# Four-layer image network with selective scans, DFT mixing and attention

A Trainium2 kernel in Tile, and a series of changes to it. Each change is traced through the code, then its result is given.

The kernel runs four images through four layers, each layer passing its result to the next in DRAM. In `layer0`, the generator `before` normalises an image, computes gates and a nine-tap convolution on TensorE, and stores the results in the `z`, `xr` and `xw` scratch buffers. A loop over units `(b, k, c)` of 16 slots each then fetches chunks of these buffers and runs four scan directions, while `before` for the next image is advanced piece by piece through a `Side`. For image 0 the argument `later` calls its function at once; for later images it files the call under a slot number, and `flush` issues it there. Semaphores follow from the order in which the code names reads and writes of a tile, and the slots of a tag are handed on when the earlier tile's accesses are over.

## The inputs

The reference program's inputs, by name, type and shape:

~~~text
x: float32 [4, 64, 64, 128]
L0_conv_in_proj_w: float32 [512, 128]
L0_conv_conv_w: float32 [256, 1, 3, 3]
L0_conv_conv_b: float32 [256]
L0_conv_x_proj_weight: float32 [4, 40, 256]
L0_conv_dt_projs_weight: float32 [4, 256, 8]
L0_conv_dt_projs_bias: float32 [4, 256]
L0_conv_A_logs: float32 [1024, 16]
L0_conv_Ds: float32 [1024]
L0_conv_out_norm_w: float32 [256]
L0_conv_out_norm_b: float32 [256]
L0_conv_out_proj_w: float32 [128, 256]
L1_conv_w1: float32 [128, 128, 16, 2]
L1_conv_w2: float32 [128, 128, 16, 2]
L1_conv_ff_w0: float32 [128, 512]
L1_conv_ff_b0: float32 [512]
L1_conv_ff_w1: float32 [512, 128]
L1_conv_ff_b1: float32 [128]
L1_conv_ln_g: float32 [128]
L1_conv_ln_b: float32 [128]
L2_conv_key_w: float32 [1, 16, 16, 9, 2]
L2_conv_key_skip_w: float32 [1, 16]
L2_conv_key_skip_b: float32 [16]
L2_conv_query_w: float32 [1, 16, 16, 9, 2]
L2_conv_query_skip_w: float32 [1, 16]
L2_conv_query_skip_b: float32 [16]
L2_conv_value_w: float32 [1, 16, 16, 9, 2]
L2_conv_value_skip_w: float32 [1, 16]
L2_conv_value_skip_b: float32 [16]
L2_conv_proj_w: float32 [16, 1, 32, 17, 2]
L2_conv_proj_skip_w: float32 [16, 1]
L2_conv_proj_skip_b: float32 [1]
L2_conv_norm1_g: float32 [1]
L2_conv_norm1_b: float32 [1]
L2_conv_attn_norm_g: float32 [1]
L2_conv_attn_norm_b: float32 [1]
L2_conv_norm2_g: float32 [1]
L2_conv_norm2_b: float32 [1]
L2_conv_mixer_w1: float32 [1, 1, 32, 17, 2]
L2_conv_mixer_skip_w1: float32 [1, 1]
L2_conv_mixer_skip_b1: float32 [1]
L2_conv_mixer_norm_g1: float32 [1]
L2_conv_mixer_norm_b1: float32 [1]
L2_conv_mixer_w2: float32 [1, 1, 32, 17, 2]
L2_conv_mixer_skip_w2: float32 [1, 1]
L2_conv_mixer_skip_b2: float32 [1]
L2_conv_mixer_norm_g2: float32 [1]
L2_conv_mixer_norm_b2: float32 [1]
L2_conv_mixer_out_g: float32 [1]
L2_conv_mixer_out_b: float32 [1]
L3_conv_qkv_w: float32 [384, 128]
L3_conv_qkv_b: float32 [384]
L3_conv_rpb: float32 [4, 13, 13]
L3_conv_proj_w: float32 [128, 128]
L3_conv_proj_b: float32 [128]
~~~

## The kernel

This version passes the check below. Parts that the changes do not touch are left out, as marked.

~~~python
import itertools
from contextlib import ExitStack
from copy import copy
import numpy as np
import concourse.bass as bass
import concourse.tile as tile
from concourse import mybir
from concourse.masks import make_identity
F32 = mybir.dt.float32
AF = mybir.ActivationFunctionType
ALU = mybir.AluOpType
AX = mybir.AxisListType
PSUM = bass.MemoryType.PSUM
P = 128
Q = 68
NB = 4
NT = 4096
DM = 128
NJ = NT // P
CH = 512
NCH = NT // CH
K4 = 4
WD = 32 * 129 * 16
NS = 16
class Shared:
    def __init__(self, tc, pool, A):
        nc = tc.nc
        self.nc, self.tc = nc, tc
        self.ident = pool.tile([P, P], F32, name="ident")
        make_identity(nc, self.ident)
        self.gmat = pool.tile([P, P], F32, name="gmat")
        nc.sync.dma_start(self.gmat, A["c_gmat"])
        self.eps5 = pool.tile([P, 1], F32, name="eps5")
        nc.vector.memset(self.eps5, 1e-5)
    def rstd(self, pool, var, shape, tag):
        r = pool.tile(shape, F32, name=tag)
        self.nc.scalar.activation(r, var, AF.Sqrt, bias=self.eps5[: shape[0]])
        self.nc.vector.reciprocal(r, r)
        return r
    def group_norm(self, src, psum, small, keep=None, tag="gt"):
        nc = self.nc
        st = small.tile([P, NCH, 6], F32, name="gn_st")
        for c in range(NCH):
            ps = psum.tile([P, CH], F32, name="gn_ps", tag=tag)
            for q in range(4):
                nc.tensor.transpose(ps[:, q * P : (q + 1) * P], src(4 * c + q), self.ident)
            nc.vector.bn_stats(st[:, c, :], ps)
            if keep is not None:
                nc.scalar.copy(keep[:, c * CH : (c + 1) * CH], ps)
        return self.group_scale(st, psum, small, tag)
    def group_scale(self, st, psum, small, tag, rstd=None):
        nc = self.nc
        mv = small.tile([P, 2], F32, name="gn_mv")
        nc.vector.bn_aggr(mv, st)
        gm = psum.tile([P, 1], F32, name="gn_gm", tag=tag)
        nc.tensor.matmul(gm, lhsT=self.gmat, rhs=mv[:, 0:1], start=True, stop=True)
        gms = small.tile([P, 1], F32, name="gn_gms")
        nc.vector.tensor_copy(gms, gm)
        d = small.tile([P, 1], F32, name="gn_d")
        nc.vector.tensor_tensor(d, mv[:, 0:1], gms, ALU.subtract)
        nc.vector.scalar_tensor_tensor(d, d, d, mv[:, 1:2], ALU.mult, ALU.add)
        gv = psum.tile([P, 1], F32, name="gn_gv", tag=tag)
        nc.tensor.matmul(gv, lhsT=self.gmat, rhs=d, start=True, stop=True)
        s = (rstd or self.rstd)(small, gv, [P, 1], "gn_s")
        o = small.tile([P, 1], F32, name="gn_o")
        nc.vector.scalar_tensor_tensor(o, gms, -1.0, s, ALU.mult, ALU.mult)
        return s, o
def layer0(sh, A, x_in, x_out, scr):
    tc, nc = sh.tc, sh.nc
    with ExitStack() as ctx:
        pool = lambda name, bufs, **kw: ctx.enter_context(tc.tile_pool(name=name, bufs=bufs, **kw))
# ... lines 72 to 79 left out
        w_in = wp.tile([P, 4, P], F32, name="w_in")
        nc.sync.dma_start(w_in, A["in_proj"].rearrange("i (m d) -> i m d", d=P))
        cols = wp.tile([P, 14], F32, name="cols")
# ... lines 83 to 86 left out
        conv_nb = wp.tile([P, 2], F32, name="conv_nb")
        nc.vector.tensor_scalar(conv_nb, conv_b, -1.0, None, ALU.mult)
        w_x = wp.tile([P, 2, K4, 48], F32, name="w_x")
        nc.sync.dma_start(w_x, A["x_proj"].rearrange("(s p) k c -> p s k c", p=P))
        w_dt = wp.tile([65, K4, 2 * P], F32, name="w_dt")
# ... lines 92 to 94 left out
        xds = [wp.tile([65, CH], F32, name=f"xd{n}") for n in range(2)]
# ... lines 96 to 98 left out
        def exp_rstd(pool, var, shape, tag):
            r = pool.tile(shape, F32, name=tag)
            nc.scalar.activation(r, var, AF.Ln, bias=sh.eps5[: shape[0]])
            nc.scalar.activation(r, r, AF.Exp, scale=-0.5)
            return r
        w_out = wp.tile([P, 2, P], F32, name="w_out")
        nc.sync.dma_start(w_out, A["out_proj"].rearrange("(s p) o -> p s o", p=P))
        zeros = wp.tile([P, WD // P], F32, name="zeros")
        nc.vector.memset(zeros, 0.0)
        for name in ("W00", "W01", "W10", "W11"):
            for g in range(4):
                nc.sync.dma_start(scr(name)[g].rearrange("(p f) -> p f", p=P), zeros)
        A_neg = wp.tile([P, K4, 2, NS], F32, name="A_neg")
        nc.sync.dma_start(A_neg, A["A_logs"].rearrange("(k s p) n -> p k s n", k=K4, s=2))
        nc.scalar.activation(A_neg, A_neg, AF.Exp)
        nc.vector.tensor_scalar(A_neg, A_neg, -1.0, None, ALU.mult)
        D_sum = wp.tile([P, 2], F32, name="D_sum")
        nc.vector.tensor_reduce(D_sum, Ds.rearrange("p k s -> p s k"), AX.X, ALU.add)
        D_diag = wp.tile([P, 2, P], F32, name="D_diag")
        for s in range(2):
            nc.vector.tensor_scalar(D_diag[:, s, :], sh.ident, D_sum[:, s : s + 1], None, ALU.mult)
        taps = wp.tile([P, 2, 9, P], F32, name="taps")
        nc.sync.dma_start(taps, A["conv_rows"].partition_broadcast(P))
        for s in range(2):
            tap = taps[:, s]
            nc.vector.tensor_tensor(tap, tap, w_in[:, s : s + 1, :].to_broadcast([P, 9, P]), ALU.mult)
        tiles = lambda ap: ap.rearrange("(q p) d -> p q d", p=P)
        def before(b, bank, later):
            st = small.tile([P, NCH, 6], F32, name="gn_st")
            for c in range(NCH):
                yield "l"
                t = tmp.tile([P, 4, DM], F32, name="xs", tag="t2", bufs=4)
                nc.sync.dma_start(t, tiles(x_in(b)[c * CH : (c + 1) * CH, :]))
                yield "m"
                pt = bank("gn_ps")
                for q in range(4):
                    nc.tensor.transpose(pt[:, q * P : (q + 1) * P], t[:, q, :], sh.ident)
                later("dve", lambda c=c, pt=pt: nc.vector.bn_stats(st[:, c, :], pt))
            yield "m"
            s_, o_ = sh.group_scale(st, psm, small, "m", exp_rstd)
            def rows():
                xn = tmp.tile([P, 10, 66], F32, name="xn", bufs=3)
                nc.gpsimd.memset(xn[:, :, 0:66:65], 0.0)
                return xn
            def gates(xn, c):
                for s in range(2):
                    yield "z"
                    zp = bank("zp")
                    nc.tensor.matmul(zp, lhsT=w_in[:, 2 + s, :], rhs=xn[:, 1:9, 1:65], start=True, stop=True)
                    silu(zp, 0.0, 0.0, scr(f"z{b % 3}")[s, :, c * CH : (c + 1) * CH], later, (0, 0, 1))
            xn, ahead = None, rows()
            nc.gpsimd.memset(ahead[:, 0, :], 0.0)
            for c in range(NCH + 1):
                behind, xn = xn, ahead
                if c < NCH:
                    yield "l"
                    t = tmp.tile([P, 4, DM], F32, name="xt", tag="t2", bufs=4)
                    nc.sync.dma_start(t, tiles(x_in(b)[c * CH : (c + 1) * CH, :]))
                    if c < NCH - 1:
                        ahead = rows()
                    else:
                        nc.gpsimd.memset(xn[:, 9, :], 0.0)
                    yield "x"
                    pt = bank("x_ps")
                    for q in range(4):
                        nc.tensor.transpose(pt[:, q * P : (q + 1) * P], t[:, q, :], sh.ident)
                    grid = pt.rearrange("p (h w) -> p h w", w=64)
                    parts = [(xn[:, 1:9, 1:65], grid)]
                    if c > 0:
                        parts.append((behind[:, 9:10, 1:65], grid[:, 0:1]))
                    if c < NCH - 1:
                        parts.append((ahead[:, 0:1, 1:65], grid[:, 7:8]))
                    for dst, src in parts:
                        later("dve", nc.vector.tensor_scalar, dst, src, s_, o_, ALU.mult, ALU.add)
                    if b > 0:
                        yield from gates(xn, c)
                if c == 0:
                    continue
                if b == 0:
                    yield from gates(behind, c - 1)
                for s in range(2):
                    for t in range(9):
                        yield "c"
                        if t == 0:
                            pm = bank("cv")
                        dy, dx = divmod(t, 3)
                        nc.tensor.matmul(
                            pm,
                            lhsT=taps[:, s, t, :],
                            rhs=behind[:, dy : dy + 8, dx : dx + 64],
                            start=(t == 0),
                            stop=(t == 8),
                        )
                    bias = conv_b[:, s : s + 1], conv_nb[:, s : s + 1]
                    xo = silu(pm, *bias, scr(f"xr{b % 2}")[s, :, (c - 1) * CH : c * CH], later, (0, 1, 2))
                    later("act0", by_columns, xo, scr(f"xw{b % 2}")[s], c - 1, slots=4)
        def silu(v, bias, minus, dst, later, wait):
            e = tmp.tile([P, CH], F32, name="e", tag="t2", bufs=4)
            def product():
                nc.vector.scalar_tensor_tensor(e, v, bias, e, ALU.add, ALU.mult)
                nc.sync.dma_start(dst, e)
            later("act0", nc.scalar.activation, e, v, AF.Exp, scale=-1.0, bias=minus)
            later("act1", nc.scalar.activation, e, e, AF.Ln, bias=1.0, slots=1 + wait[0])
            later("act0" if wait[1] else "act2", nc.scalar.activation, e, e, AF.Exp, scale=-1.0, slots=1 + wait[1])
            later("dve", product, slots=1 + wait[2])
            return e
        def by_columns(xo, dst, c):
            xw = tmp.tile([P, 64, 8], F32, name="xw", tag="t2", bufs=4)
            nc.scalar.copy(xw.rearrange("p w h -> p h w"), xo.rearrange("p (h w) -> p h w", w=64))
            nc.sync.dma_start(dst.rearrange("p (w h) -> p w h", h=64)[:, :, 8 * c : 8 * c + 8], xw)
        def after(b, st, later, bands):
            for c in bands:
                yield "l"
                rows = slice(c * CH, (c + 1) * CH)
                y = tmp.tile([P, 4, 2 * P], F32, name="yf", tag="t4", bufs=4)
                nc.sync.dma_start(y, tiles(scr(f"y2{b % 2}")[rows, :]))
                z = tmp.tile([P, 2, CH], F32, name="zf", tag="t4", bufs=4)
                nc.sync.dma_start(z, scr(f"z{b % 3}")[:, :, rows].rearrange("s p t -> p s t"))
                mv = small.tile([P, 4, 2], F32, name="ln_mv")
                for q in range(4):
                    nc.vector.bn_aggr(mv[:, q, :], st[:, 4 * c + q])
                rs = small.tile([P, 4], F32, name="ln_r")
                later("act1", nc.scalar.activation, rs, mv[:, :, 1], AF.Ln, bias=sh.eps5)
                yield "n"
                nb = spare("nb")[:, 0:4]
                nc.scalar.activation(nb, rs, AF.Exp, scale=-0.5)
                for q in range(4):
                    later("dve", normed, y[:, q, :], mv[:, q, 0:1], nb[:, q : q + 1])
                yg = tmp.tile([P, 2, CH], F32, name="yg", bufs=2)
                for s in range(2):
                    yield "m"
                    pt = spare("pg")
                    for q in range(4):
                        nc.tensor.transpose(pt[:, q * P : (q + 1) * P], y[:, q, s * P : (s + 1) * P], sh.ident)
                    norm = dict(scale=on_w[:, s : s + 1], bias=on_b[:, s : s + 1])
                    later("act0", nc.scalar.activation, yg[:, s, :], pt, AF.Identity, **norm)
                yield "f"
                xr = tmp.tile([P, 4, DM], F32, name="xr", tag="t2", bufs=4)
                nc.sync.dma_start(xr, tiles(x_in(b)[rows, :]))
                nc.gpsimd.tensor_tensor(yg, yg, z, ALU.mult)
                yield "m"
                op = spare("op").rearrange("p (q d) -> p q d", q=4)
                for q in range(4):
                    for s in range(2):
                        nc.tensor.matmul(
                            op[:, q, :], lhsT=yg[:, s, q * P : (q + 1) * P], rhs=w_out[:, s, :], start=(s == 0), stop=(s == 1)
                        )
                later("dve", residual, b, rows, xr, op, slots=2)
        def normed(y, mean, factor):
            nc.vector.scalar_tensor_tensor(y, y, mean, factor.to_broadcast([P, 2 * P]), ALU.subtract, ALU.mult)
        def residual(b, rows, xr, op):
            nc.vector.tensor_tensor(xr, xr, op, ALU.add)
            nc.sync.dma_start(tiles(x_out(b)[rows, :]), xr)
        def fetch(b, k, c):
            u = tmp.tile([P, 2, CH], F32, name="u")
            pc = NCH - 1 - c if k >= 2 else c
            nc.sync.dma_start(
                u, scr(f"xw{b % 2}" if k % 2 else f"xr{b % 2}")[:, :, pc * CH : (pc + 1) * CH].rearrange("s p t -> p s t")
            )
            return u, (u[:, :, ::-1] if k >= 2 else u)
        def inputs(k, c, u, par):
            xd, bd, Wd = xds[c % 2], scr(f"B{(NCH * k + c) % 3}"), scr(f"W{k // 2}{par}")
            delta = tmp.tile([P, 2, CH], F32, name="delta")
            du = tmp.tile([P, 2, CH], F32, name="du")
            bank = {}
            def project():
                bank["x"] = spare("xd_ps")[0:48, :]
                for s in range(2):
                    nc.tensor.matmul(bank["x"], lhsT=w_x[:, s, k, :], rhs=u[:, s, :], start=(s == 0), stop=(s == 1))
            def rows():
                nc.scalar.copy(xd[0:24, :], bank["x"][0:24, :])
                nc.sync.dma_start(bd, xd[8:24, :])
            def blocks():
                Ct = tmp.tile([48, 32, 16], F32, name="Ct")[32:48]
                nc.scalar.copy(Ct, bank["x"][32:48, :].rearrange("n (a t) -> n t a", t=32))
                for g in range(4):
                    flat = Wd[g, 496 : 496 + 32 * 127 * 16] if k >= 2 else Wd[g]
                    cells = flat.rearrange("(t m a) -> t m a", t=32, a=16)[:, 0:97:32, :].rearrange("t n a -> n t a")
                    nc.sync.dma_start(cells, Ct[4 * g : 4 * g + 4])
            def step(s):
                bank[s] = spare("dp")
                nc.tensor.matmul(bank[s], lhsT=w_dt[:, k, s * P : (s + 1) * P], rhs=xd, start=True, stop=True)
            def grown(s):
                nc.scalar.activation(delta[:, s, :], bank[s], AF.Exp)
            def logged(s):
                nc.scalar.activation(delta[:, s, :], delta[:, s, :], AF.Ln, bias=1.0)
            def limited(s):
                nc.vector.scalar_tensor_tensor(delta[:, s, :], delta[:, s, :], 88.0, bank[s], ALU.min, ALU.max)
            def weigh():
                nc.gpsimd.tensor_tensor(du, delta, u, ALU.mult)
# ... lines 289 to 293 left out
        def broadcast(bd, g):
            Bb = tmp.tile([P, 4, CH], F32, name="Bb", bufs=3)
            nc.sync.dma_start(Bb, bd[4 * g : 4 * g + 4, :].partition_broadcast(P))
            return Bb
        spare = lambda name: psm.tile([P, CH], F32, name=name, tag="m")
        ring = [0]
        def any_bank(name):
            ring[0] += 1
            return spare(name) if ring[0] % 4 == 0 else psx.tile([P, CH], F32, name=name, tag="x")
        for _ in before(0, any_bank, lambda place, f, *a, slots=1, **kw: f(*a, **kw)):
            pass
        units = [(b, k, c) for b in range(NB) for k in (1, 3, 0, 2) for c in range(NCH)]
        per = len(units) // NB
        u, v = fetch(*units[0])
# ... lines 308 to 313 left out
        LAG = 7
        queue = []
        copied = None
        def transposed():
            nonlocal copied
            todo, copied = copied, None
            pt = None
            if queue:
                G = queue[0]
                q = G["q"]
                G["q"] += 1
                pt = ps.tile([P, 4, 2, P], F32, name="pt")
                for j in range(4):
                    t0 = q * P + j * 32
                    for s in range(2):
                        nc.tensor.transpose(
                            pt[:, j, s, :], G["h"][:, s, t0 : t0 + 32, :].rearrange("p t n -> p (t n)"), sh.ident
                        )
                if q == 3:
# ... lines 333 to 335 left out
            if pt is not None:
                hT = tmp.tile([P, 4, 2 * P], F32, name="hT")
                copied = G, q, hT
                return lambda: nc.scalar.copy(hT, pt.rearrange("p j s d -> p j (s d)"))
            return lambda: None
        def products(G, q, hT):
            U = G["unit"]
# ... lines 343 to 345 left out
            if U["yT"][e] is None:
                U["yT"][e] = psy.tile([P, 2, 2 * P], F32, name=f"yT{e}")
                if U["k"] == 0:
                    for r in range(2):
                        for s in range(2):
                            t0 = (2 * e + r) * P
                            nc.tensor.matmul(
                                U["yT"][e][:, r, s * P : (s + 1) * P],
                                lhsT=U["u"][:, s, t0 : t0 + P],
                                rhs=D_diag[:, s, :],
# ... lines 356 to 360 left out
            for j in range(4):
                jo = 3 - j if rev else j
                nc.tensor.matmul(
                    U["yT"][e][32 * jo : 32 * jo + 32, qo % 2, :],
                    lhsT=U["Ws"][G["g"]][:, :, 4 * q + j],
                    rhs=hT[:, j, :],
# ... lines 367 to 371 left out
            if G["g"] == 3 and q % 2:
                y, k = U["y"], U["k"]
                ye = y[:, 2 * e : 2 * e + 2, :]
                if k == 1:
                    nc.scalar.copy(ye, U["yT"][e])
                else:
                    nc.vector.tensor_tensor(ye, ye, U["yT"][e], ALU.add)
                if k == 2:
                    for r in range(2):
                        nc.vector.bn_stats(U["st"][:, 4 * U["pc"] + 2 * e + r, 0, :], y[:, 2 * e + r, :])
                if q == 3:
                    nc.sync.dma_start(U["dst"](k), y)
        order = {mybir.EngineType.PE, mybir.EngineType.Activation, mybir.EngineType.DVE, mybir.EngineType.Pool}
        sides = []
        taken = 0
        TABLE = {
            (6, "pe"): ("x",),
            (7, "act1"): ("xc", "cc"),
            (7, "pe"): ("d0",),
            (8, "act0"): ("e0",),
            (8, "act2"): ("l0",),
            (9, "dve"): ("m0",),
            (9, "pe"): ("d1",),
            (10, "act0"): ("e1",),
            (10, "act2"): ("l1",),
            (11, "dve"): ("m1",),
            (12, "pool"): ("du",),
        }
        SIDE = dict(
# ... lines 401 to 408 left out
        SPACE = dict(m=1, x=1, n=1, z=2, c=3)
        todo = {}
        slot = 0
        def later(place, f, *a, slots=1, **kw):
            todo.setdefault((slot + slots, place), []).append(lambda: f(*a, **kw))
        def flush(place, at=None):
            for f in todo.pop((slot if at is None else at, place), ()):
                f()
        def flush_all():
            for at in range(slot, slot + 6):
                for place in ("dve", "act0", "act1", "act2"):
                    flush(place, at)
        with tc.manual_schedule(engines=order):
            for i, (b, k, c) in enumerate(units):
                if i % per == 0:
                    ln_st = small.tile([P, NJ, 1, 6], F32, name="ln_st")
                    if b + 1 < NB:
                        sides.insert(0, Side(before(b + 1, spare, later), 17 + 8 * 22, NS * i, 28 * NS))
                rev = k >= 2
                pc = NCH - 1 - c if rev else c
                dst = lambda n, pc=pc, b=b: tiles(scr(f"y2{b % 2}" if n == 2 else f"y{n}")[pc * CH : (pc + 1) * CH, :])
                delta, du = ready
                if c == 0:
                    state = small.tile([P, 2, NS], F32, name="state")
                    nc.gpsimd.memset(state, 0.0)
                unit = dict(k=k, rev=rev, pc=pc, u=u, yT=[None, None], started=set(), st=ln_st, dst=dst)
                Ws = unit["Ws"] = {}
                do = None
                def steps(n, place):
                    if do is not None:
                        for name in TABLE.get((n, place), ()):
                            do[name]()
                for n in range(NS):
                    slot = NS * i + n
                    g, q = divmod(n, 4)
                    if q == 0:
# ... lines 445 to 449 left out
                        h = tmp.tile([P, 2, CH, 4], F32, name="h", bufs=3)
                        G = dict(unit=unit, g=g, h=h, q=0)
                    dB = tmp.tile([P, 2, CH], F32, name="dB", bufs=3)
                    nc.gpsimd.tensor_tensor(dB, du, B_now[:, q : q + 1, :].to_broadcast([P, 2, CH]), ALU.mult)
                    flush("dve")
                    steps(n, "dve")
                    for s in range(2):
                        dA = psx.tile([P, CH], F32, name="dA", tag="x")
# ... lines 458 to 462 left out
                        flush(f"act{s}")
                    copy = transposed() if slot >= LAG else (lambda: None)
                    copy()
                    steps(n, "act2")
                    flush("act2")
                    if q == 2:
                        W = Ws[g] = tmp.tile([P, 32, 16], F32, name="W", bufs=4)
                        nc.sync.dma_start(W, Wd[g, 0 : P * CH].rearrange("(p t a) -> p t a", p=P, a=16))
                    if q == 3:
                        queue.append(G)
                        if c < NCH - 1:
                            nc.sync.dma_start(state[:, :, 4 * g : 4 * g + 4], h[:, :, CH - 1, :])
                    if i + 1 < len(units):
# ... lines 476 to 480 left out
                    if n == 10:
                        y = unit["y"] = tmp.tile([P, 4, 2 * P], F32, name="y", tag="t4", bufs=4)
                        if k == 0:
                            src = scr("y3").rearrange("(w q r) d -> r w q d", w=64, r=2)
                            for r in range(2):
                                nc.sync.dma_start(y[64 * r : 64 * r + 64], src[r, :, 4 * c : 4 * c + 4, :])
# ... lines 487 to 516 left out
class Side:
    def __init__(self, pieces, count, first, slots, loads=()):
        self.pieces, self.count, self.first, self.slots, self.loads = pieces, count, first, slots, list(loads)
        self.done, self.run, self.free_at = 0, 0, first
        self.need = next(pieces)
    @property
    def inside(self):
        return self.need == "c" and self.run % 9 > 0
    def due(self, slot):
        wait = self.need == "l" and self.loads and slot < self.loads[0]
        return not wait and slot >= self.free_at and self.done * self.slots <= (slot - self.first) * self.count
    def step(self):
        if self.need == "l" and self.loads:
            self.loads.pop(0)
        self.done += 1
        self.run = self.run + 1 if self.need == "c" else 0
        self.need = next(self.pieces, None)
    def finish(self, flush):
        while self.need:
            flush()
            self.step()
        flush()
def layer1_weights(sh, A, wp):
    nc = sh.nc
    w = {}
    w["an"] = wp.tile([P, 96], F32, name="c_an1")
    nc.scalar.dma_start(w["an"], A["c_an1"])
    for name in ("w1", "w2"):
        w[name] = wp.tile([P, 16, 2, P], F32, name=name)
        nc.sync.dma_start(w[name], A[name])
    w["ff0"] = wp.tile([P, 4, P], F32, name="ff0")
    nc.scalar.dma_start(w["ff0"], A["ff_w0"].rearrange("i (f k) -> i f k", k=P))
    w["ff1"] = wp.tile([P, 4, P], F32, name="ff1")
    nc.scalar.dma_start(w["ff1"], A["ff_w1"].rearrange("(f k) o -> k f o", k=P))
    w["b0"] = wp.tile([P, 4], F32, name="b0")
    nc.scalar.dma_start(w["b0"], A["ff_b0"])
    w["rows"] = wp.tile([P, 3, P], F32, name="rows1")
    nc.scalar.dma_start(w["rows"], A["l1_rows"].partition_broadcast(P))
    w["sy"] = wp.tile([P, 256], F32, name="c_sy1")
    nc.scalar.dma_start(w["sy"], A["c_sy1"])
    return w
def layer1_image(sh, w, pools, x_dram, x_out, x=None):
    nc = sh.nc
    big, tmp, small, ps = pools
    if x is None:
        x = big.tile([P, NJ, DM], F32, name="x1")
        load_image(nc, x, x_dram)
    s_, o_ = sh.group_norm(lambda j: x[:, j, :], ps, small, tag="a")
    o8 = small.tile([P, 1], F32, name="o8")
    nc.vector.tensor_scalar(o8, o_, 8.0, None, ALU.mult)
    hT = big.tile([P, NT], F32, name="hT", bufs=1)
    for axis in range(2):
        if axis == 0:
            xa = x
        else:
            xa = big.tile([P, NJ, DM], F32, name="xa", bufs=1)
# ... lines 573 to 575 left out
        U = tmp.tile([P, 3, 16, 64], F32, name="U1", bufs=1)
        for g in range(NJ // 4):
            pu = ps.tile([P, 4 * 96], F32, name="pu", tag="a")
# ... lines 579 to 587 left out
        G = tmp.tile([P, 64, 16, 2], F32, name="G1", bufs=1)
        wm = w["w1"] if axis == 0 else w["w2"]
        for g in range(4):
            pg = ps.tile([P, 4, 2, 64], F32, name="pg", tag="b")
# ... lines 592 to 596 left out
        for g in range(4):
            pt = ps.tile([P, 4, P], F32, name="pt", tag="a")
# ... lines 599 to 601 left out
            GT = tmp.tile([P, 4, P], F32, name="GT1")
            nc.scalar.copy(GT, pt)
            for q in range(0, 4, 2):
                ph = ps.tile([P, 8, 64], F32, name="ph", tag="b")
# ... lines 606 to 620 left out
    for c in range(NCH):
        h1 = tmp.tile([P, 4, CH], F32, name="h1")
        for f in range(4):
            pf = ps.tile([P, CH], F32, name="pf", tag="a")
            nc.tensor.matmul(pf, lhsT=w["ff0"][:, f, :], rhs=hT[:, c * CH : (c + 1) * CH], start=True, stop=True)
            nc.scalar.activation(h1[:, f, :], pf, AF.Relu, bias=w["b0"][:, f : f + 1])
        po = ps.tile([P, 4, DM], F32, name="po", tag="b")
# ... lines 628 to 633 left out
        h2 = tmp.tile([P, 4, DM], F32, name="h2")
        nc.vector.tensor_tensor(h2, po, row(0), ALU.add)
        st = small.tile([P, 4, 6], F32, name="ln_st")
        mv = small.tile([P, 4, 2], F32, name="ln_mv")
# ... lines 638 to 650 left out
def load_image(nc, x, x_dram):
    for q in range(4):
        nc.sync.dma_start(
            x[:, 8 * q : 8 * q + 8, :], x_dram[1024 * q : 1024 * q + 1024, :].rearrange("(j p) d -> p j d", p=P)
        )
def layer1(sh, A, x_in, x_out, l2w, wt):
    tc, nc = sh.tc, sh.nc
    with ExitStack() as ctx:
        pool = lambda name, bufs, **kw: ctx.enter_context(tc.tile_pool(name=name, bufs=bufs, **kw))
        pools = pool("l1big", 2), pool("l1tmp", 2), pool("l1small", 2), pool("l1ps", 4, space=PSUM)
        wp = pool("l1w", 1)
        x = pools[0].tile([P, NJ, DM], F32, name="x1")
# ... lines 663 to 670 left out
def layer2_weights(sh, A, wp, setup, ps, wt):
    nc = sh.nc
    w = {}
    def load(name, shape, src, pool=wp, eng=nc.sync):
        w[name] = pool.tile(shape, F32, name=name)
        eng.dma_start(w[name], src)
        return w[name]
# ... lines 678 to 687 left out
    for name, n0, n1 in (("wqk", 0, 1), ("wvp", 2, 4)):
        w[name] = wp.tile([P, 8], F32, name=name)
# ... lines 690 to 693 left out
    w["i_fan"] = wp.tile([64, 2, 64], F32, name="i_fan")
    for a in range(2):
        nc.vector.tensor_copy(w["i_fan"][:, a, :], sh.ident[:64, :64])
    w["i_sum"] = wp.tile([P, 64], F32, name="i_sum")
    nc.vector.tensor_tensor(w["i_sum"], sh.ident[:, 0:64], sh.ident[:, 64:128], ALU.add)
    w["ones"] = wp.tile([P, P], F32, name="ones")
    nc.vector.memset(w["ones"], 1.0)
    w["tokM"] = wp.tile([P, P], F32, name="tokM")
# ... lines 702 to 705 left out
    def three(name):
        return load(name, [Q, 32, 16], A[name], setup, nc.scalar)
# ... lines 708 to 712 left out
    W = setup.tile([Q, 32, 16], F32, name="Wpv")
# ... lines 714 to 722 left out
    W2 = setup.tile([Q, 32, 2, 8], F32, name="Wpv2")
    nc.vector.tensor_copy(W2, W.rearrange("p r (h e) -> p r e h", e=2))
    for g in range(4):
        pw = ps.tile([P, Q], F32, name="pw", tag="a")
        nc.tensor.transpose(pw, W2[:, 8 * g : 8 * g + 8].rearrange("p r e h -> p (r e h)"), sh.ident[:Q, :Q])
        wr = setup.tile([P, Q], F32, name="wr", bufs=2)
        nc.vector.tensor_copy(wr, pw)
        nc.sync.dma_start(wt[8 * g : 8 * g + 8].rearrange("r e (h m) -> (r e h) m", m=Q), wr)
    t = setup.tile([1, 16], F32, name="dc_t")
    nc.vector.tensor_tensor(t, pa[0:1, 0, :], rows[0:1, 4], ALU.add)
    nc.vector.tensor_tensor(t, t, rows[0:1, 3], ALU.mult)
    w["dc"] = wp.tile([1, 1], F32, name="dc")
# ... lines 735 to 751 left out
    ):
        w[name] = wp.tile([P, 3, 16], F32, name=name)
        tt(w[name], a0, b0, ALU.mult)
        t = setup.tile([P, 3, 16], F32, name="qk_t")
# ... lines 756 to 759 left out
    w["Wb"] = wp.tile([P, 16], F32, name="Wb")
# ... lines 761 to 764 left out
    def __init__(self, nc):
        self.nc, self.free, self.t, self.first = nc, {}, 0.0, None
# ... lines 767 to 781 left out
    def __getattr__(self, name):
        engine = getattr(self.nc, name)
        class Engine:
            def __getattr__(_, op):
                f = getattr(engine, op)
                def call(*args, **kw):
                    r = f(*args, **kw)
                    self.spend(name, op, args[0] if args else kw["out"])
                    return r
                return call
        return Engine()
# ... lines 793 to 814 left out
def layer2_image(sh, w, pools, x_in, x_out, scr, wt, parity, beside):
    nc = sh.nc
    big, tmp, small, ps = pools
    T = [P, NJ, DM]
# ... lines 819 to 822 left out
    own = lambda shape, name, pool=small: pool.tile(shape, F32, name=f"{name}_{parity}")
    col = lambda name: own([P, NJ], name)
    large = lambda name, shape=T: big.tile(shape, F32, name=name, tag="big", bufs=7)
    held = lambda shape, name: ps.tile(shape, F32, name=name, tag=f"held{parity}", bufs=1)
    def token_stats(src):
        st = own([P, NJ, 6], "in_st")
        for j in range(NJ):
# ... lines 830 to 846 left out
    def norm_scale(var, n, name):
        sc = col(name)
        nc.scalar.activation(sc, var, AF.Sqrt, bias=sh.eps5)
        yield True
        nc.vector.reciprocal(sc, sc)
        ts(sc, sc, scal(n), None, ALU.mult)
        return sc
    def minus_mean(mu, sc, name):
        sf = col(name)
        stt(sf, mu, -1.0, sc, ALU.mult, ALU.mult)
        return sf
    def affine(out, src, sc, sf, c):
        for j in range(8 * c, 8 * c + 8):
            if sf is None:
                nc.scalar.activation(out[:, j, :], src[:, j, :], AF.Copy, scale=sc[:, j : j + 1])
            else:
                nc.scalar.activation(
                    out[:, j, :], src[:, j, :], AF.Identity, scale=sc[:, j : j + 1], bias=sf[:, j : j + 1]
                )
    def by_rows(out, src, v, c, op):
        tt(out[:, C4[c], :], src[:, C4[c], :], v[:, C4[c]].unsqueeze(2).to_broadcast([P, 8, DM]), op)
    def dft_y(src):
        U = large("U2", [P, 64, 2, 32])
        for g in range(NJ // 4):
            pu = ps.tile([P, 4, P], F32, name="pu", tag="a")
            for q in range(4):
                nc.tensor.matmul(pu[:, q, :], lhsT=src[:, 4 * g + q, :], rhs=w["an"], start=True, stop=True)
            nc.scalar.copy(U[:, 8 * g : 8 * g + 8].rearrange("p t q r -> p (t q r)"), pu.rearrange("p q m -> p (q m)"))
            yield g == 7
        return U
    def synthesis(Z, put):
        def columns(g0):
            S = tmp.tile([P, 4, 2, P], F32, name="S2", bufs=3)
            for e in range(0, 4, 2):
                pa = ps.tile([P, 2, 256], F32, name="pa", tag="a")
# ... lines 882 to 892 left out
        S = columns(0)
        yield False
        for g0 in range(0, 16, 4):
            S_next = columns(g0 + 4) if g0 < 12 else None
            for u in range(2):
                pb = ps.tile([P, 4, DM], F32, name="pb", tag="b")
# ... lines 899 to 907 left out
            S = S_next
            yield g0 == 12
    def at(t, u, g0):
        return t.rearrange("p (g u) c -> p u g c", u=2)[:, u, g0 : g0 + 4, :]
# ... lines 912 to 915 left out
    for c in range(NCH):
        pg = ps.tile([P, CH], F32, name="pg", tag="a")
# ... lines 918 to 923 left out
    pso = ps.tile([P, 2, DM], F32, name="pso", tag="a")
# ... lines 925 to 952 left out
    pc = ps.tile([P, 66], F32, name="pc", tag="a")
# ... lines 954 to 968 left out
    U = yield from dft_y(xg)
    Xs = own([P, 32, Q], "Xs", tmp)
    for g in range(8):
        px = ps.tile([64, 4, Q], F32, name="px", tag="b")
# ... lines 973 to 984 left out
    XG = w["XG"][parity]
# ... lines 986 to 996 left out
    for v, r0, r1 in ((1, 0, 8), (2, 8, 9), (0, 9, 16), (3, 16, 17), (0, 17, 24), (1, 24, 32), (None, 0, 0)):
        nr = r1 - r0
        if nr:
            V = tmp.tile([66, 64, 8], F32, name="V2", tag="S2", bufs=3)
            pv = ps.tile([66, 64, nr], F32, name="pv", tag="a")
# ... lines 1002 to 1011 left out
    pT = ps.tile([P, 5, 64], F32, name="pT", tag="a")
    for n in range(5):
        nc.tensor.transpose(pT[:, n, :], XG[:, n, :], sh.ident[:64, :64])
    TT = own([P, 5, 64], "TT")
    nc.vector.tensor_copy(TT, pT)
    G = own([64, 64], "G2")
    stt(G, pG, scT[:64], sc_row[:64], ALU.mult, ALU.mult)
    yield True
    Z = large("Z2", [P, 4, 16, 64])
    H = [P, 16, 64]
# ... lines 1022 to 1032 left out
    SH = [P, 8, 64]
    S = own(SH, "Sc", tmp)
    pG2 = ps.tile([P, 64], F32, name="pG2", tag="a")
# ... lines 1036 to 1038 left out
    psc = ps.tile(SH, F32, name="psc", tag="b")
# ... lines 1040 to 1062 left out
    PT = own([P, 4, 2, 64], "PT", tmp)
    pp = ps.tile([P, 4, P], F32, name="pp", tag="b")
# ... lines 1065 to 1079 left out
    pbt = ps.tile([P, 64], F32, name="pbt", tag="a")
    nc.tensor.matmul(pbt, lhsT=Pb.rearrange("p u s -> p (u s)"), rhs=w["i_sum"], start=True, stop=True)
    BD = w["BD"][parity]
    for u in range(2):
        nc.vector.tensor_copy(BD[64 * u : 64 * u + 64, 64 * u : 64 * u + 64], pbt[64 * u : 64 * u + 64, :])
    BI = own([P, P], "BI")
    stt(BI, BD, scT, sh.ident, ALU.mult, ALU.add)
    yield True
    pbs = ps.tile([P, 1], F32, name="pbs", tag="a")
# ... lines 1089 to 1092 left out
    for c in range(NCH):
        part = slice(c * CH, (c + 1) * CH)
        pk = ps.tile([P, CH], F32, name="pk", tag="b")
# ... lines 1096 to 1108 left out
    else:
        for g in range(4):
            pzs = [ps.tile([Q, 8, 64], F32, name="pz", tag="b") for _ in beside]
            for e in range(8):
                r = 8 * g + e
                wr = tmp.tile([P, 8, Q], F32, name="wr2", bufs=3)
# ... lines 1115 to 1118 left out
                for n, (X, T, _) in enumerate(beside):
                    WX = tmp.tile([P, 8, Q], F32, name="WX", bufs=3)
# ... lines 1121 to 1151 left out
    def spectral(src, mix):
        U = yield from dft_y(src)
        Zm = own([Q, 64, 32], "Zp", tmp)
        for g in range(4):
            px = ps.tile([Q, 16, 32], F32, name="pq", tag="b")
# ... lines 1157 to 1220 left out
def layer2(sh, w, wp, x_in, x_out, scr, wt):
    tc, nc = sh.tc, sh.nc
    with ExitStack() as ctx:
        pool = lambda name, bufs, **kw: ctx.enter_context(tc.tile_pool(name=name, bufs=bufs, **kw))
        ps = pool("l2ps", 3, space=PSUM)
        for name, shape in (("XG", [64, 5, P]), ("BD", [P, P])):
            w[name] = [wp.tile(shape, F32, name=f"{name}{n}") for n in range(2)]
# ... lines 1228 to 1238 left out
        def image(b):
            n = free.pop(0)
            yield from layer2_image(paced, w, pools, x_in(b), x_out(b), (scr(n), scr(2 + n)), wt, n, pairs[b // 2])
            free.append(n)
        with tc.manual_schedule(engines=engines):
            paced.nc.in_turn((image(b) for b in range(NB)), 2)
def layer3(sh, A, x_in, out, v_pads):
    tc, nc = sh.tc, sh.nc
    tt = nc.vector.tensor_tensor
    with ExitStack() as ctx:
        pool = lambda name, bufs, **kw: ctx.enter_context(tc.tile_pool(name=name, bufs=bufs, **kw))
# ... lines 1250 to 1258 left out
        ):
            w[name] = wp.tile(shape, F32, name=name)
            nc.sync.dma_start(w[name], src)
        scale = 32**-0.5
        qb = wp.tile([P, 1], F32, name="qb")
        nc.vector.tensor_scalar(qb, w["qkv_b"][:, 0:1], scale, None, ALU.mult)
        kps = [wp.tile([P, 70, 70], F32, name=f"kp{n}") for n in range(2)]
        zero = wp.tile([70, 3, P], F32, name="zero")
# ... lines 1267 to 1277 left out
        NU = NB * 32
        image = {}
        def front(b):
            ring = itertools.count()
            def bank(name):
                if b == 0 and next(ring) % 3:
                    return psS.tile([P, 2, CH], F32, name="ps3")[:, 0, :]
                return psM.tile([P, CH], F32, name=name, tag="m")
            x = big.tile([P, NJ, DM], F32, name="x3")
            load_image(nc, x, x_in(b))
            xn = big.tile([P, NT], F32, name="xn3")
            image[b] = x, xn
            yield
            st = small.tile([P, NCH, 6], F32, name="gn_st", bufs=2)
# ... lines 1292 to 1304 left out
            for c in range(NCH):
# ... lines 1306 to 1314 left out
                vt = tmp.tile([P, 4, P], F32, name="vt")
# ... lines 1316 to 1332 left out
        def queries(b, by):
            pq = psM.tile([P, CH], F32, name="pq3", tag="m")
# ... lines 1335 to 1337 left out
            q = tmp.tile([P, 8, 64], F32, name="q3")
# ... lines 1339 to 1345 left out
            V = tmp.tile([98, 8, 2, P], F32, name="V3", bufs=3)
# ... lines 1347 to 1351 left out
        def transpose(U, e, copy):
            pt = psT.tile([98, 2, 2, P], F32, name="pt3")
            for half in range(2):
                for hp in range(2):
                    nc.tensor.transpose(pt[:, half, hp, :], U["S"][:, e, hp, 98 * half : 98 * half + 98], sh.ident)
            U["PT"][e] = tmp.tile([98, 2, 2, P], F32, name="PT3", bufs=4)
            copy(U["PT"][e], pt)
        def project(b, by, OT):
            pj = psM.tile([P, 4, DM], F32, name="pj3", tag="m")
# ... lines 1361 to 1368 left out
            ot = tmp.tile([P, 4, DM], F32, name="ot3")
# ... lines 1370 to 1376 left out
        with tc.manual_schedule(engines=engines):
# ... lines 1378 to 1380 left out
            for s in range(NU + 6):
# ... lines 1382 to 1385 left out
                if s - 2 in units:
                    U = units[s - 2]
# ... lines 1388 to 1390 left out
                if s - 1 in units:
                    U = units[s - 1]
                    sm = U["sm"] = small.tile([P, 4], F32, name="sm3")
# ... lines 1394 to 1397 left out
                if s < NU:
                    q, V = rows[s // 4]
                    ps = psS.tile([P, 2, CH], F32, name="ps3")
# ... lines 1401 to 1413 left out
                if s < NU:
                    S = tmp.tile([P, 2, 2, 196], F32, name="S3", bufs=6)
# ... lines 1416 to 1421 left out
                    mx = small.tile([P, 4], F32, name="mx3")
# ... lines 1423 to 1427 left out
                if s - 5 in units:
                    U = units.pop(s - 5)
                    ob, op = divmod(s - 5, 32)
                    oy, o2 = divmod(op, 4)
                    if o2 == 0:
                        po = psO.tile([P, 8, 64], F32, name="po3")
# ... lines 1434 to 1444 left out
                    if o2 == 3:
                        OT = tmp.tile([P, 8, 64], F32, name="OT")
# ... lines 1447 to 1462 left out
def network(tc, A, out):
    nc = tc.nc
    with ExitStack() as ctx:
        const = ctx.enter_context(tc.tile_pool(name="const", bufs=1))
        dram = ctx.enter_context(tc.tile_pool(name="dram", bufs=1, space=bass.MemoryType.DRAM))
        sh = Shared(tc, const, A)
        x1, x2, x3 = ([dram.tile([NT, DM], F32, name=f"x{n}_{b}") for b in range(NB)] for n in (1, 2, 3))
        scr = [dram.tile([NT, DM], F32, name=f"scr{n}") for n in range(4)]
        wt = dram.tile([32, 2, 8 * Q], F32, name="wt2")
        l0 = {n: dram.tile([NT, 2 * P], F32, name=f"l0_{n}") for n in ("y0", "y1", "y20", "y21", "y3")}
        l0 |= {n: dram.tile([2, P, NT], F32, name=f"l0_{n}") for n in ("xr0", "xr1", "xw0", "xw1", "z0", "z1", "z2")}
        l0 |= {f"W{n}": dram.tile([4, WD], F32, name=f"l0_W{n}") for n in ("00", "01", "10", "11")}
        l0 |= {f"B{n}": dram.tile([NS, CH], F32, name=f"l0_B{n}") for n in range(3)}
        layer0(sh, A, lambda b: A["x"][b], lambda b: x1[b], l0.__getitem__)
        l2w = ctx.enter_context(tc.tile_pool(name="l2w", bufs=1))
        w2 = layer1(sh, A, lambda b: x1[b], lambda b: x2[b], l2w, wt)
        layer2(sh, w2, l2w, lambda b: x2[b], lambda b: x3[b], lambda n: scr[n], wt)
        v_pads = [dram.tile([70, 70, DM], F32, name=f"l3_v{n}") for n in range(2)]
# ... lines 1481 to 1581 left out
    def quad(blocks):
        q = np.zeros((4, 17) + blocks[0].shape[1:], np.float32)
        for n, v in enumerate(blocks):
            q[n, : len(v)] = v
        return q.reshape((Q,) + q.shape[2:])
# ... lines 1587 to 1631 left out
def kernel(**inputs):
# ... lines 1633 to 1636 left out
    for name, a in {**constants(), **lay_out({k: np.asarray(v) for k, v in inputs.items()})}.items():
        arrays[f"in_{name}"] = a
        A[name] = nc.dram_tensor(f"in_{name}", a.shape, mybir.dt.from_np(a.dtype), kind="ExternalInput").ap()
    out = nc.dram_tensor("out", (4, NT, DM), F32, kind="ExternalOutput").ap()
# ... lines 1641 to 1645 left out
~~~

## The check

Each version is built for the chip and then run in the instruction-level simulator with its race detector on. The run must end, and the outputs must be finite and agree with the reference within bounds. A version can fail by a data race (a PSUM bank conflict among them), a semaphore race, a deadlock, NaN or inf, wrong values, a read of memory that it has not written, or a refusal by the build. The simulator fills memory that was never written with NaN and refuses most reads of bytes that still belong to an earlier tile. Tile gives a tile its slot at its first write; tiles of one tag take their slots in the order in which the code first writes them, while other ready work may be reordered; a deadlock over slots is found when the kernel is built.

## Change 1, to the kernel above

~~~diff
--- before.py
+++ after.py
@@ -185,7 +185,7 @@
                         nc.tensor.matmul(
                             pm,
                             lhsT=taps[:, s, t, :],
-                            rhs=behind[:, dy : dy + 8, dx : dx + 64],
+                            rhs=xn[:, dy : dy + 8, dx : dx + 64],
                             start=(t == 0),
                             stop=(t == 8),
                         )
~~~

The nine tap matmuls of the convolution in `before` now take their moving operand from `xn` instead of `behind`. Two things are to be checked: whether the tile read by the taps holds the chunk whose result `silu` stores at `(c - 1) * CH`, and whether all ten rows of that tile, row 9 included, are written before the taps with `dy` of 2 read them.

`behind, xn = xn, ahead` at the head of trips 1 to 7 makes `behind` the tile of chunk `c - 1` and `xn` the tile of chunk `c`. `silu` still stores at `(c - 1) * CH : c * CH`. On trips 1 to 7 the taps therefore convolve one chunk and file the result as the chunk before it, which is a fault of values.

The rows of the tiles of chunks 1 to 6 are filled over three trips. For chunk 1, row 0 comes on trip 0 through `ahead[:, 0:1, 1:65]`, rows 1 to 8 on trip 1 through `xn[:, 1:9, 1:65]`, and row 9 on trip 2 through `behind[:, 9:10, 1:65]`. `rows()` itself zeroes only columns 0 and 65.

In image 0 `later` calls at once, so code order holds. On trip 1, `t` of 6 gives `dy` 2 and `dx` 0, and the matmul reads rows 2 to 9, columns 0 to 63, of `xn`. Columns 1 to 63 of row 9 have no write yet; theirs stands behind this read. The seventh tap of the first convolution reads unwritten bytes, before any misplaced result has been stored.

Verdict: it reads memory that it has not written, or goes out of bounds.

Result: the version read memory that it had not written, or went out of bounds.

~~~text
RuntimeError: Attempt to read data for sbuf tensor xn_264 (id: 38) accessed memory that's partially uninitialized
~~~

## Change 2, to the kernel above

~~~diff
--- before.py
+++ after.py
@@ -136,46 +136,40 @@
                 later("dve", lambda c=c, pt=pt: nc.vector.bn_stats(st[:, c, :], pt))
             yield "m"
             s_, o_ = sh.group_scale(st, psm, small, "m", exp_rstd)
-            def rows():
-                xn = tmp.tile([P, 10, 66], F32, name="xn", bufs=3)
+            for c in range(NCH):
+                yield "l"
+                r0, r1 = max(8 * c - 1, 0), min(8 * c + 9, 64)
+                j0, j1 = r0 // 2, (r1 + 1) // 2
+                t = tmp.tile([P, 6, DM], F32, name="xt", bufs=1)
+                nc.sync.dma_start(t[:, 0 : j1 - j0], tiles(x_in(b)[j0 * P : j1 * P, :]))
+                xn = tmp.tile([P, 10, 66], F32, name="xn")
                 nc.gpsimd.memset(xn[:, :, 0:66:65], 0.0)
-                return xn
-            def gates(xn, c):
+                if c == 0:
+                    nc.gpsimd.memset(xn[:, 0, :], 0.0)
+                if c == NCH - 1:
+                    nc.gpsimd.memset(xn[:, 9, :], 0.0)
+                for j in range(j0, j1, 3):
+                    yield "x"
+                    e = min(j + 3, j1)
+                    pt = bank("x_ps")
+                    for q in range(j, e):
+                        nc.tensor.transpose(pt[:, (q - j) * P : (q - j + 1) * P], t[:, q - j0, :], sh.ident)
+                    a, z = max(r0, 2 * j), min(r1, 2 * e)
+                    later(
+                        "dve",
+                        nc.vector.tensor_scalar,
+                        xn[:, a - 8 * c + 1 : z - 8 * c + 1, 1:65],
+                        pt.rearrange("p (h w) -> p h w", w=64)[:, a - 2 * j : z - 2 * j],
+                        s_,
+                        o_,
+                        ALU.mult,
+                        ALU.add,
+                    )
                 for s in range(2):
                     yield "z"
                     zp = bank("zp")
                     nc.tensor.matmul(zp, lhsT=w_in[:, 2 + s, :], rhs=xn[:, 1:9, 1:65], start=True, stop=True)
                     silu(zp, 0.0, 0.0, scr(f"z{b % 3}")[s, :, c * CH : (c + 1) * CH], later, (0, 0, 1))
-            xn, ahead = None, rows()
-            nc.gpsimd.memset(ahead[:, 0, :], 0.0)
-            for c in range(NCH + 1):
-                behind, xn = xn, ahead
-                if c < NCH:
-                    yield "l"
-                    t = tmp.tile([P, 4, DM], F32, name="xt", tag="t2", bufs=4)
-                    nc.sync.dma_start(t, tiles(x_in(b)[c * CH : (c + 1) * CH, :]))
-                    if c < NCH - 1:
-                        ahead = rows()
-                    else:
-                        nc.gpsimd.memset(xn[:, 9, :], 0.0)
-                    yield "x"
-                    pt = bank("x_ps")
-                    for q in range(4):
-                        nc.tensor.transpose(pt[:, q * P : (q + 1) * P], t[:, q, :], sh.ident)
-                    grid = pt.rearrange("p (h w) -> p h w", w=64)
-                    parts = [(xn[:, 1:9, 1:65], grid)]
-                    if c > 0:
-                        parts.append((behind[:, 9:10, 1:65], grid[:, 0:1]))
-                    if c < NCH - 1:
-                        parts.append((ahead[:, 0:1, 1:65], grid[:, 7:8]))
-                    for dst, src in parts:
-                        later("dve", nc.vector.tensor_scalar, dst, src, s_, o_, ALU.mult, ALU.add)
-                    if b > 0:
-                        yield from gates(xn, c)
-                if c == 0:
-                    continue
-                if b == 0:
-                    yield from gates(behind, c - 1)
                 for s in range(2):
                     for t in range(9):
                         yield "c"
@@ -185,13 +179,13 @@
                         nc.tensor.matmul(
                             pm,
                             lhsT=taps[:, s, t, :],
-                            rhs=behind[:, dy : dy + 8, dx : dx + 64],
+                            rhs=xn[:, dy : dy + 8, dx : dx + 64],
                             start=(t == 0),
                             stop=(t == 8),
                         )
                     bias = conv_b[:, s : s + 1], conv_nb[:, s : s + 1]
-                    xo = silu(pm, *bias, scr(f"xr{b % 2}")[s, :, (c - 1) * CH : c * CH], later, (0, 1, 2))
-                    later("act0", by_columns, xo, scr(f"xw{b % 2}")[s], c - 1, slots=4)
+                    xo = silu(pm, *bias, scr(f"xr{b % 2}")[s, :, c * CH : (c + 1) * CH], later, (0, 1, 2))
+                    later("act0", by_columns, xo, scr(f"xw{b % 2}")[s], c, slots=4)
         def silu(v, bias, minus, dst, later, wait):
             e = tmp.tile([P, CH], F32, name="e", tag="t2", bufs=4)
             def product():
@@ -423,7 +417,7 @@
                 if i % per == 0:
                     ln_st = small.tile([P, NJ, 1, 6], F32, name="ln_st")
                     if b + 1 < NB:
-                        sides.insert(0, Side(before(b + 1, spare, later), 17 + 8 * 22, NS * i, 28 * NS))
+                        sides.insert(0, Side(before(b + 1, spare, later), 17 + 8 * 23, NS * i, 28 * NS))
                 rev = k >= 2
                 pc = NCH - 1 - c if rev else c
                 dst = lambda n, pc=pc, b=b: tiles(scr(f"y2{b % 2}" if n == 2 else f"y{n}")[pc * CH : (pc + 1) * CH, :])
~~~

Each chunk in `before` now loads its own neighbouring rows and fills one `xn` tile from two groups of transposes, in place of passing rows between `behind`, `xn` and `ahead`. Two things are to be checked: whether the memsets and the two `tensor_scalar` ranges cover every element of `xn`, and whether the calls deferred through `later` are issued before the gate and tap matmuls that read `xn`.

Row r of `xn` holds image row `8 * c - 1 + r`, and `xn[:, :, 0:66:65]` zeroes columns 0 and 65 of all ten rows. Chunks 1 to 6 load six tiles of two rows, from `j0` = 4c - 1. The first group fills rows 0 to 4 from source rows 1 to 5, the second rows 5 to 9 from source rows 0 to 4. Chunk 0 fills rows 1 to 6 and 7 to 9, with row 0 from a memset; chunk 7 fills 0 to 4 and 5 to 8, with row 9 from a memset. Every element is written.

In image 0 `later` calls at once, ahead of the gates. For later images an "x" piece files its call under `slot + 1`, where `flush("dve")` issues it. `SPACE` lists the same distance, 1, for "x", and `due` holds a piece until `free_at`. The kernel above already sends "x" straight to a "z" that reads the deferred rows 1 to 8; here the second "x" stands before that "z", and the taps follow two "z" pieces later. One load, two "x", two "z" and 18 taps make the 23 of the new count.

Verdict: it passes the check.

Result: the version passed the check.

## Change 3, on top of change 2

~~~diff
--- before.py
+++ after.py
@@ -149,7 +149,7 @@
                 if c == NCH - 1:
                     nc.gpsimd.memset(xn[:, 9, :], 0.0)
                 for j in range(j0, j1, 3):
-                    yield "x"
+                    yield "m"
                     e = min(j + 3, j1)
                     pt = bank("x_ps")
                     for q in range(j, e):
@@ -198,7 +198,7 @@
             return e
         def by_columns(xo, dst, c):
             xw = tmp.tile([P, 64, 8], F32, name="xw", tag="t2", bufs=4)
-            nc.scalar.copy(xw.rearrange("p w h -> p h w"), xo.rearrange("p (h w) -> p h w", w=64))
+            nc.scalar.copy(xw, xo.rearrange("p (h w) -> p w h", w=64))
             nc.sync.dma_start(dst.rearrange("p (w h) -> p w h", h=64)[:, :, 8 * c : 8 * c + 8], xw)
         def after(b, st, later, bands):
             for c in bands:
~~~

The transpose pieces in `before` now yield "m" instead of "x", and the copy in `by_columns` permutes its source view rather than its destination view. Two things are to be checked: whether the deferred writes of `xn` still precede the matmuls that read it when the pieces run in "m" places, and whether the copy puts element `h * 64 + w` of `xo` at `xw[:, w, h]`.

In image 0 the generator is drained by `for _ in before(...)`, which ignores the labels, and its `later` calls at once. For the other images the `tensor_scalar` is filed under `slot + 1` whatever label the piece has, since `later` uses `slot`, `slots` and the place and does not see the label. `SPACE` gives "m" and "x" the same 1, and `Side` distinguishes only "l" and "c". `before` already relies on that distance after an "m": the eighth statistics piece defers `bn_stats` by one slot, and the piece right behind it calls `group_scale`, whose `bn_aggr` reads `st`. The deferred writes of `xn` are therefore issued ahead of the next piece, and so ahead of the gates and taps.

`xo` has 512 elements, split by `w=64` into 8 rows h. The view `p w h` puts element `h * 64 + w` at index (w, h), and `xw` of shape `[P, 64, 8]` is written in its own order, so that element lands in `xw[:, w, h]`. All 64 * 8 places are written once. The partition stays in dim 0 of both operands, which the Trainium skill's SBUF page requires.

Verdict: it passes the check.

Result: the version passed the check.

## Change 4, on top of change 2

~~~diff
--- before.py
+++ after.py
@@ -136,35 +136,11 @@
                 later("dve", lambda c=c, pt=pt: nc.vector.bn_stats(st[:, c, :], pt))
             yield "m"
             s_, o_ = sh.group_scale(st, psm, small, "m", exp_rstd)
-            for c in range(NCH):
-                yield "l"
-                r0, r1 = max(8 * c - 1, 0), min(8 * c + 9, 64)
-                j0, j1 = r0 // 2, (r1 + 1) // 2
-                t = tmp.tile([P, 6, DM], F32, name="xt", bufs=1)
-                nc.sync.dma_start(t[:, 0 : j1 - j0], tiles(x_in(b)[j0 * P : j1 * P, :]))
-                xn = tmp.tile([P, 10, 66], F32, name="xn")
+            def rows():
+                xn = tmp.tile([P, 10, 66], F32, name="xn", bufs=3)
                 nc.gpsimd.memset(xn[:, :, 0:66:65], 0.0)
-                if c == 0:
-                    nc.gpsimd.memset(xn[:, 0, :], 0.0)
-                if c == NCH - 1:
-                    nc.gpsimd.memset(xn[:, 9, :], 0.0)
-                for j in range(j0, j1, 3):
-                    yield "x"
-                    e = min(j + 3, j1)
-                    pt = bank("x_ps")
-                    for q in range(j, e):
-                        nc.tensor.transpose(pt[:, (q - j) * P : (q - j + 1) * P], t[:, q - j0, :], sh.ident)
-                    a, z = max(r0, 2 * j), min(r1, 2 * e)
-                    later(
-                        "dve",
-                        nc.vector.tensor_scalar,
-                        xn[:, a - 8 * c + 1 : z - 8 * c + 1, 1:65],
-                        pt.rearrange("p (h w) -> p h w", w=64)[:, a - 2 * j : z - 2 * j],
-                        s_,
-                        o_,
-                        ALU.mult,
-                        ALU.add,
-                    )
+                return xn
+            def gates(xn, c):
                 for s in range(2):
                     yield "z"
                     zp = bank("zp")
@@ -417,7 +393,7 @@
                 if i % per == 0:
                     ln_st = small.tile([P, NJ, 1, 6], F32, name="ln_st")
                     if b + 1 < NB:
-                        sides.insert(0, Side(before(b + 1, spare, later), 17 + 8 * 23, NS * i, 28 * NS))
+                        sides.insert(0, Side(before(b + 1, spare, later), 17 + 8 * 22, NS * i, 28 * NS))
                 rev = k >= 2
                 pc = NCH - 1 - c if rev else c
                 dst = lambda n, pc=pc, b=b: tiles(scr(f"y2{b % 2}" if n == 2 else f"y{n}")[pc * CH : (pc + 1) * CH, :])
~~~

In `before`, the head of the chunk loop with its load, transposes and `tensor_scalar` calls gives way to definitions of `rows` and `gates`, and the `Side` count becomes `17 + 8 * 22`. Two things are to be checked: whether every chunk of the `xr`, `xw` and `z` buffers is written before `fetch` and `after` read it, and whether the pieces that `before` yields agree with that count.

`def gates(xn, c):` stands at the indentation of the loop it replaces, and the code below it is one level deeper. The gate matmuls, the nine taps, both `silu` calls and the `by_columns` call all become the body of `gates`. Nothing in `before` calls `gates` or `rows`; the next statement at its own level is `def silu`. `before` therefore ends after `group_scale`, and no chunk of any `xr`, `xw` or `z` buffer is ever written.

The pieces are the eight pairs of "l" and "m" and one more "m", 17 in all, against a count of 193. That disagreement alone stops nothing: `step` sets `need` to None when the generator is exhausted, and `count` only sets the pace.

The first reader decides. `units` puts k = 1 in front, so `fetch(*units[0])` is `fetch(0, 1, 0)`, and `k % 2` selects `xw0`. Its `dma_start` loads columns 0 to 511 of both halves from a DRAM tile that the simulator has filled with NaN. The whole of `xw0` is in that state, so NaN is read by this load before the first scan.

Verdict: it produces NaN or inf.

Result: the version produced NaN or inf.

~~~text
NonfiniteError: l0_xw0_93 has 131072 nan elements, 100%
~~~
